# A change to a kernel

A Trainium2 kernel in raw Bass. Each change is traced through the code before it is run; then its result is given, and at the end why.

## The inputs

From the reference program:

~~~python
kernel_name = 'mk_sandwich_d1_jaxref_r8_2fe901'
~~~

The reference program's inputs, by name, type and shape:

~~~text
L0_attn_x: float32 [1, 2048, 128]
L0_attn_Wq: float32 [128, 128]
L0_attn_Wk: float32 [128, 128]
L0_attn_Wv: float32 [128, 128]
L0_attn_gq: float32 [8]
L0_attn_gk: float32 [8]
L0_attn_Wo: float32 [128, 128]
L0_attn_bo: float32 [128]
L0_attn_ln_w: float32 [128]
L0_attn_ln_b: float32 [128]
L0_ffn_ln_gamma: float32 [128]
L0_ffn_ln_beta: float32 [128]
L0_ffn_router_w: float32 [128, 8]
L0_ffn_gate_up_w: float32 [8, 128, 1024]
L0_ffn_down_w: float32 [8, 512, 128]
L0_ffn_shared_gate_up_w: float32 [128, 256]
L0_ffn_shared_down_w: float32 [128, 128]
~~~

## The kernel

This version passes the check below. Parts that the changes do not touch are left out, as marked.

~~~python
from contextlib import ExitStack
import concourse.bass as bass
from concourse import mybir
P = 128
T = 2048
D = 128
H = 16
HD = D // H
SLOTS = 4
G = 4
NG = H // G
TB = 512
SUB = TB // P
NB = T // TB
ST = T // P
E = 8
# ... lines 17 to 19 left out
NT = 15
NU = NT + 1
# ... lines 22 to 24 left out
LAG = 3
# ... lines 26 to 32 left out
I32 = mybir.dt.int32
# ... lines 34 to 41 left out
V_GROW, V_BROW = V_BO + D, V_BO + 2 * D
NCONST, NVEC = C_TILE + NT, 5 + HD + 3 * D
# ... lines 44 to 54 stand in the diff
            ("square", 2), ("turn", 1), ("tokens", 3), ("rounds", 1), ("high", 2), ("project", 3), ("rounds", 1),
            ("square", 3), ("turn", 2), ("rounds", 2), ("high", 3), ("rounds", 3), ("turn", 3)]
WIDE_FROM = 9
def score_pair(n):
# ... lines 59 to 68 stand in the diff
        def sb(name, shape, dt=F32):
            return ctx.enter_context(nc.sbuf_tensor(name, shape, dt))
        def sem(name):
            return ctx.enter_context(nc.semaphore(name))
# ... lines 73 to 77 left out
        hid_hi = sb("hid_hi", [P, LAG, TB], F16)
        hid_lo = sb("hid_lo", [P, LAG, TB], F16)
# ... lines 80 to 92 left out
        xrow = sb("xrow", [P, SUB, 2 * D], F16)
# ... lines 94 to 98 left out
        y_tok = sb("y_tok", [P, 2, SUB, D])
# ... lines 100 to 107 left out
        mv = sb("mv", [P, ST, 2])
# ... lines 109 to 119 left out
        twt = sb("twt", [P, 2, 2, SUB])
# ... lines 121 to 129 left out
        slotf = sb("slotf", [P, 2 * SUB])
# ... lines 131 to 144 stand in the diff
        def gu_in(e):
            return work[:, e * WE:e * WE + (2 * F if e < E else 2 * P)]
        def down_in(e):
# ... lines 148 to 153 stand in the diff
                return pro_ctx.enter_context(nc.sbuf_tensor(name, shape, dt))
            x_sb = scratch("x_sb", [P, ST, D])
# ... lines 156 to 168 left out
        q_out = y_tok[:].rearrange("p n s d -> p (n s d)").bitcast(F16).rearrange("p (g t) -> p g t", g=NG)
        sq = pwork[:, 6 * TB:8 * TB].rearrange("p (n d) -> p n d", d=HD)
        split = pwork[:, 8 * TB:12 * TB].bitcast(F16).rearrange(
            "p (w n s d) -> p w n s d", w=2, s=SLOTS, d=HD)
        q_dram = nc.dram_tensor("q_dram", (NB, P, NG, TB), F16).ap()
        gu_dram = nc.dram_tensor("gu_dram", (E, P, 4 * F), F16).ap()
# ... lines 175 to 181 stand in the diff
        UO = ctx.enter_context(nc.psum_tensor("UO", [P, 2, TB], F32))
        UB, OB = UO[:, 0, :], UO[:, 1, :]
# ... lines 184 to 195 left out
        xs_cleared = sem("xs_cleared")
# ... lines 197 to 205 left out
        slot_ready = sem("slot_ready")
        tile_ready = sem("tile_ready")
        row_ready = sem("row_ready")
        scattered = sem("scattered")
        tiles_in = [sem(f"tiles_in{n}") for n in range(3)]
        tile_mm = sem("tile_mm")
        tile_turned = sem("tile_turned")
        gu_loaded = [sem(f"gu_loaded{n}") for n in range(GS)]
        dn_loaded = [sem(f"dn_loaded{n}") for n in range(DS)]
        y_ready = sem("y_ready")
        y_saved = sem("y_saved")
        y_gathered = sem("y_gathered")
        setup = sem("setup")
        pro = sem("pro")
        h_ready = sem("h_ready")
        hT_mm = sem("hT_mm")
# ... lines 222 to 232 left out
        q_saved = sem("q_saved")
# ... lines 234 to 246 left out
        diff_ready = sem("diff_ready")
        twt_ready = sem("twt_ready")
        gate_mm = sem("gate_mm")
        up_mm = sem("up_mm")
        gate_clipped = sem("gate_clipped")
        prod_ready = sem("prod_ready")
        sg_ready = sem("sg_ready")
        hid_ready = sem("hid_ready")
        hid_high = sem("hid_high")
        hid_split = sem("hid_split")
        down_mm = sem("down_mm")
        out_ready = sem("out_ready")
        out_saved = sem("out_saved")
        def late(i):
            return i == NB
# ... lines 262 to 265 left out
        def shared_bank(i):
            return UB if late(i) else GB[:]
        def y_bank(i, u):
            return ((OB if u % 2 else AV[:]) if late(i) else GB[:])[:, 0:D]
# ... lines 270 to 277 left out
        def scale(n):
            return scl[:, n:n + 1]
# ... lines 280 to 285 left out
        def rsqrt(link, v, y, t):
            link(nc.vector.tensor_scalar(t.bitcast(I32), v.bitcast(I32), 1, None, ALU.logical_shift_right))
            link(nc.vector.tensor_scalar(y.bitcast(I32), t.bitcast(I32), -1.0, RSQRT_MAGIC, ALU.mult, ALU.add))
            link(nc.vector.tensor_tensor(t, y, y, ALU.mult))
            link(nc.vector.tensor_tensor(t, t, v, ALU.mult))
            link(nc.vector.scalar_tensor_tensor(out=t, in0=t, scalar=-10.0 / 3, in1=t, op0=ALU.add, op1=ALU.mult))
            link(nc.vector.scalar_tensor_tensor(out=y, in0=t, scalar=5.0, in1=y, op0=ALU.add, op1=ALU.mult))
            link(nc.vector.scalar_tensor_tensor(out=t, in0=y, scalar=-0.5 * 0.375 ** 3, in1=y, op0=ALU.mult, op1=ALU.mult))
            link(nc.vector.tensor_tensor(t, t, v, ALU.mult))
            link(nc.vector.scalar_tensor_tensor(out=y, in0=t, scalar=1.5 * 0.375, in1=y, op0=ALU.add, op1=ALU.mult))
        class Steps:
            def __init__(self, eng, s, base):
                self.eng, self.s, self.base, self.n = eng, s, base, 0
            def count(self, ins):
                self.n += 1
                ins.then_inc(self.s, 1)
            def after(self, n):
                self.eng.wait_ge(self.s, self.base + n)
# ... lines 304 to 308 left out
        def wait(eng, s, value):
            if not isinstance(value, int) or value > 0:
                eng.wait_ge(s, value)
        block = ctx.enter_context(nc.Block())
        @block.sync
        def _(sp):
# ... lines 315 to 318 left out
            sp.dma_start(x_sb[:, SUB:ST, :], x[:, SUB:ST, :]).then_inc(in_xs, 16)
# ... lines 320 to 323 left out
            sp.dma_start(xs_dram.rearrange("(n p) d -> p n d", p=P),
                         gu_ring[:].rearrange("p n d -> p (n d)")[:, 0:NT * 2 * D].rearrange("p (n d) -> p n d", d=2 * D)).then_inc(xs_cleared, 16)
            for b in range(NB):
                sp.wait_ge(qk_copied, 4 * b + 2)
                sp.dma_start(q_dram[b], q_out if b else qT[:]).then_inc(q_saved, 16)
            def stage(i, g):
                sp.wait_ge(gateb_mm, i * NG + g + 1)
                sp.wait_ge(score_mm, 2 * (i * ROUNDS + (g + 1) * ST))
                sp.dma_start(qT[:, g, :], q_dram[i + 1, :, g, :]).then_inc(q_staged[g], 16)
            def residual(i):
                wait(sp, out_ready, i - 2)
                sp.dma_start(x1[i % 2], x[:, (i - 1) * SUB:i * SUB, :]).then_inc(in_x1, 16)
            def save_weights(e):
                sp.wait_ge(weights_split, e + 1)
                sp.dma_start(gu_dram[e], gu_ring[:, e % GS, :]).then_inc(weights_saved[e % GS], 16)
# ... lines 339 to 345 stand in the diff
                sp.dma_start(gu_ring[:, m % GS, :], gu_dram[bass.ds(e, 1)].rearrange("o p n -> p (o n)")).then_inc(gu_loaded[m % GS], 16)
                if m >= DS:
                    n = m - DS
                    sp.wait_ge(down_mm, n // NT * NU + n % NT + 2)
                sp.dma_start(dn_ring[:, m % DS, :], dn_dram[bass.ds(e, 1)].rearrange("o p n -> p (o n)")).then_inc(dn_loaded[m % DS], 16)
            def load_tiles(i, n):
                t0, t1 = ((0, 2), (2, 8), (8, NT))[n]
                if n == 0:
                    sp.wait_ge(scattered, i * 2 * SUB * 16)
                    wait(sp, tile_mm, (i - 1) * NT)
# ... lines 356 to 386 stand in the diff
            stage(0, 0)
# ... lines 388 to 400 left out
            for i in range(1, NB + 1):
# ... lines 402 to 407 stand in the diff
                sp.wait_ge(q_staged[g], (NB - 1) * 16)
        @block.gpsimd
        def _(pool):
            nc.gpsimd.memset(gu_ring[:].rearrange("p n d -> p (n d)")[:, 0:NT * 2 * D], 0.0).then_inc(cleared, 1)
            for b in range(NB):
                for done, src, dst in ((hi_ready, (0, 0), HIGH_AGAIN), (lo_ready, LOW_SLOT, LOW_AGAIN)):
                    for w in (0, 1):
# ... lines 415 to 454 stand in the diff
                act.dma_start(dst[:], src).then_inc(in_const, 16)
            act.wait_ge(setup, 1)
            nc.scalar.activation(twt[:, 0, 0, 0:1], sig_bias[:], ACT.Sigmoid).then_inc(act_warm, 1)
            def transposed(b):
                act.wait_ge(hT_mm, b + 1)
                wait(act, qkv_mm, b * SUB)
                nc.scalar.activation(hT, UB, ACT.Copy).then_inc(hT_ready, 1)
            def project(b):
                if b >= 2:
                    act.wait_ge(lo_ready, 2 * b - 2)
                for j in range(SUB):
                    act.wait_ge(qkv_mm, b * SUB + j + 1)
                    nc.scalar.activation(raw[b % 2][:, j, :], (GB, OB)[j % 2][:, 0:NQKV], ACT.Copy).then_inc(raw_ready, 1)
# ... lines 468 to 470 left out
            def high_parts(b):
                act.wait_ge(unit_ready, b + 1)
                for w in (0, 1):
                    nc.scalar.activation(split[:, w, :, 0, :].rearrange("p (s h) d -> p s h d", s=SUB),
                                         heads[b % 2][:, :, w * H:(w + 1) * H, :], ACT.Copy).then_inc(hi_ready, 1)
            def turn(b):
                for n in range(4):
                    if n == 0 and b >= 2:
                        act.wait_ge(q_saved, b * 16)
                    act.wait_ge(qk_tr, b * 4 + n + 1)
                    nc.scalar.activation(*turned_bank(b, n), ACT.Copy).then_inc(qk_copied, 1)
# ... lines 482 to 501 stand in the diff
                nc.scalar.activation(twt[:, i % 2, 1, :], tdiff[:], ACT.Sigmoid).then_inc(twt_ready, 1)
            def sigmoids(i, k):
                for half in (0, 1):
                    act.wait_ge(score_mm, i * 2 * ROUNDS + 2 * k + half + 1)
                    nc.scalar.activation(
                        res[:, k % 2, 2 * half:2 * half + 2, :].rearrange("p h t -> p (h t)"),
                        score_banks(i, k, half).rearrange("p h t -> p (h t)"), ACT.Sigmoid,
                        bias=-SHARP * THRESH, scale=SHARP / (QK_SCALE * QK_SCALE)).then_inc(sig_done, 1)
            def rounds(i, experts, first=0):
                for k in range(first, ROUNDS):
                    sigmoids(i, k)
# ... lines 513 to 521 stand in the diff
                    for k in range(done, done + b):
# ... lines 523 to 528 left out
            rounds(0, False, done)
# ... lines 530 to 535 stand in the diff
                for t in turned_with(u):
# ... lines 537 to 540 left out
        def _(pe):
            pe.wait_ge(in_qkv, 16)
            pe.wait_ge(in_const, 3 * 16)
            def turn_hidden(b, turned):
                pe.wait_ge(h_ready, b * SUB + SUB)
                wait(pe, qk_copied, 4 * turned)
                wait(pe, hT_ready, b)
                for j in range(SUB):
                    mm = nc.tensor.transpose(UB[:, j * P:(j + 1) * P], tok[:, j, :], ident)
                mm.then_inc(hT_mm, 1)
            def project_qkv(b, turned):
# ... lines 552 to 554 left out
                wait(pe, qk_copied, 4 * turned)
                for j in range(SUB):
                    wait(pe, raw_ready, max(b * SUB + j - 1, 0))
# ... lines 558 to 561 left out
            def turn_qk(b, projected, tokens):
# ... lines 563 to 565 left out
                for n in range(4):
# ... lines 567 to 571 left out
                    for gg in (0, 1):
                        for j in range(SUB):
                            first = j * H + (2 * (n % 2) + gg) * G
                            mm = nc.tensor.transpose(
                                bank[:, gg * TB + j * P:gg * TB + (j + 1) * P],
                                split[:, n // 2, first:first + G, :, :].rearrange("p n s d -> p (n s d)"), id16[:, K_IDENT:K_IDENT + P])
                    mm.then_inc(qk_tr, 1)
            def scores(i, k):
# ... lines 580 to 584 left out
                for j in range(G):
                    if j % 2 == 0:
                        wait(pe, sig_done, scores_before(2 * (i * ROUNDS + k) + j // 2))
# ... lines 588 to 591 left out
                    mm = nc.tensor.matmul(banks[:, j % 2, :], kT[r, g, s * P:(s + 1) * P], qT[r, g, :], start=True, stop=True)
                    if j % 2 == 1:
                        mm.then_inc(score_mm, 1)
            def values(i, k):
                g, s = k // ST, k % ST
                if s == 0:
                    wait(pe, coll_ready, i * NG + g)
                if i == 0:
                    pe.wait_ge(vg_ready, s // SUB + 1)
                for j in range(G):
                    if j % 2 == 0:
                        pe.wait_ge(sig_done, i * 2 * ROUNDS + 2 * k + j // 2 + 1)
# ... lines 604 to 612 stand in the diff
                    pe.wait_ge(setup, 7)
                nc.tensor.matmul(GB[:], gm_a[:], qT[:, g, :], start=True, stop=False)
                nc.tensor.matmul(GB[:], gm_b[:], qT[:, g, :], start=False, stop=True).then_inc(gateb_mm, 1)
            def project_first(i, g, readers):
                if g == 0:
                    free(readers)
# ... lines 619 to 624 left out
            def project_last(i):
                pe.wait_ge(coll_ready, i * NG)
                for j in range(SUB):
                    mm = nc.tensor.matmul(GB[:, j * D:(j + 1) * D], coll[:, NG - 1, j * P:(j + 1) * P], wo_sb[:, NG - 1, :],
                                          start=False, stop=j == SUB - 1)
                mm.then_inc(proj_mm, 1)
            def turn_tokens(i):
                pe.wait_ge(n2_ready, i)
                for j in range(SUB):
                    mm = nc.tensor.transpose(GB[:, j * P:(j + 1) * P], tok[:, j, :], ident)
                mm.then_inc(n2_mm, 1)
            def route(i):
                pe.wait_ge(xn_ready, i * 3 - 2)
# ... lines 638 to 644 stand in the diff
                    for m in range(j + 1):
                        nc.tensor.matmul(GB[:, j * E:(j + 1) * E], under if m == j else ones, mask[:, m, :], start=m == 0, stop=m == j)
                for m in range(SUB):
                    mm = nc.tensor.matmul(GB[:, SUB * E:(SUB + 1) * E], ones, mask[:, m, :], start=m == 0, stop=m == SUB - 1)
                mm.then_inc(rank_mm, 1)
            def turn_tile(i, t):
                pe.wait_ge(tiles_in[tile_group(t)], i * 16)
                if t >= 2 and late(i):
                    pe.wait_ge(tile_turned, (i - 1) * NT + t - 1)
                for w in (0, 1):
                    mm = nc.tensor.transpose(tile_bank(i, t)[:, w * P:(w + 1) * P], xg[:, t, w * P:(w + 1) * P], id16[:, K_IDENT:K_IDENT + P])
                mm.then_inc(tile_mm, 1)
            def three_passes(bank, w_hi, w_lo, v_hi, v_lo, first=True, last=True):
                for n, (w, v) in enumerate(((w_hi, v_hi), (w_hi, v_lo), (w_lo, v_hi))):
                    mm = nc.tensor.matmul(bank, w, v, start=first and n == 0, stop=last and n == 2)
                return mm
            def expand(bank, u, m, w):
# ... lines 662 to 666 left out
                for c in range(FC):
                    f = slice(c * P, (c + 1) * P)
                    mm = three_passes(bank[:, f], g[:, 0, w, f], g[:, 1, w, f], v[:, 0:P], v[:, P:2 * P])
                return mm
            def gate(i, u, readers):
                n, m = (i - 1) * NU + u, (i - 1) * NT + u - 1
                free(readers)
                if u == 0:
                    pe.wait_ge(xn_ready, i * 3)
                    pe.wait_ge(weights_split, E + 1)
                else:
                    pe.wait_ge(tile_turned, m + 1)
                    pe.wait_ge(gu_loaded[m % GS], (m // GS + 1) * 16)
                expand(gate_bank(i, u), u, m, 0).then_inc(gate_mm, 1)
                return [(gate_clipped, n + 1)]
            def up(i, u, readers):
                n, m = (i - 1) * NU + u, (i - 1) * NT + u - 1
                free(readers)
                expand(up_bank(i, u), u, m, 1).then_inc(up_mm, 1)
                return [(prod_ready, n + 1)]
            def shared_out(i, readers):
                n = (i - 1) * NU
                free(readers)
# ... lines 690 to 696 stand in the diff
            def hidden_out(i, u, readers):
                n, m = (i - 1) * NU + u, (i - 1) * NT + u - 1
                free(readers)
                pe.wait_ge(hid_split, n + 1)
                pe.wait_ge(dn_loaded[m % DS], (m // DS + 1) * 16)
# ... lines 702 to 708 stand in the diff
            def turn_tiles(i, u, readers):
                free(readers)
                for t in turned_with(u):
                    turn_tile(i, t)
                return [(tile_turned, (i - 1) * NT + turned_until(u))]
            def unit_part(i, u, part, readers):
                if part == 0:
                    return gate(i, u, readers)
                if part == 2:
                    return up(i, u, readers)
                read = []
                if u > LAG:
                    read += hidden_out(i, u - LAG, readers)
                if turned_with(u):
                    read += turn_tiles(i, u, [] if u > LAG else readers)
                return read
# ... lines 725 to 731 stand in the diff
                            project_last(i)
                        if k == TURN_ROUND:
# ... lines 734 to 758 stand in the diff
                        readers = [(gateb_copied, i * NG + g + 1)]
            def late_out(i, u):
                n = (i - 1) * NU + u
                if u == 0:
                    shared_out(i, [(prod_ready, n + LAG)])
# ... lines 764 to 785 left out
            values(NB - 1, ROUNDS - 1)
# ... lines 787 to 796 stand in the diff
                    turn_tiles(NB, u, [])
                up(NB, u, ([(prod_ready, n - 1)] if u > 0 else []) + ([(y_ready, (NB - 1) * NU + 1)] if u == LAG + 1 else []))
                if u == 0:
                    turn_tiles(NB, u, [])
            for u in range(NU - LAG, NU):
                late_out(NB, u)
        @block.vector
        def _(dve):
# ... lines 805 to 807 left out
            v.memset(pause[:], 0.0).then_inc(out_saved, 16)
            s_var, s_t, s_fac = (small[:, n, :] for n in range(3))
            def stats(link, src, first=0, count=SUB):
                for j in range(count):
                    ins = v.bn_stats(bst[:, j, :], src(j))
                    if j < count - 1:
                        link.count(ins)
                    else:
                        link(ins, alone=True)
                aggregate(link, first, count)
# ... lines 818 to 824 left out
            def variance(link, out, j0, j1, second):
                e = (1.0 + EPS, EPS * EPS) if second else (1.0, EPS)
                link(v.tensor_scalar(out, mv[:, j0:j1, 1], *e, ALU.mult, ALU.add))
# ... lines 828 to 951 left out
            def rows_split(i):
                wait(dve, scattered, (i - 1) * 2 * SUB * 16)
                v.tensor_copy(xrow[:, :, 0:D], xa).then_inc(row_ready, 1)
                dve.wait_ge(row_ready, i * 2 - 1)
                v.tensor_tensor(xrow[:, :, D:2 * D], xa, xrow[:, :, 0:D], ALU.subtract).then_inc(row_ready, 1)
            def choose(i, link):
# ... lines 958 to 965 left out
                v.tensor_tensor(tdiff[:], top[:, :, 1], top[:, :, 0], ALU.subtract).then_inc(diff_ready, 1)
# ... lines 967 to 976 left out
                v.tensor_tensor(mask[:], hot[:, 0], hot[:, 1], ALU.add).then_inc(mask_ready, 1)
            def places(i, link):
# ... lines 979 to 987 left out
                link(v.scalar_tensor_tensor(out=place[:], in0=starts[:].unsqueeze(1).to_broadcast([P, SUB, E]), scalar=float(P),
                                            in1=GB[:, 0:SUB * E].rearrange("p (s e) -> p s e", s=SUB), op0=ALU.mult, op1=ALU.add))
                link(v.tensor_tensor(picked[:], hot[:], place[:].unsqueeze(1).to_broadcast([P, 2, SUB, E]), ALU.mult))
                link(v.tensor_reduce(slotf[:], picked[:].rearrange("p n s e -> p (n s) e"), AX_X, ALU.add))
                v.tensor_copy(slot[:, i % 2, :], slotf[:]).then_inc(slot_ready, 1)
# ... lines 993 to 1010 stand in the diff
            def hidden_low(i, u):
# ... lines 1012 to 1041 stand in the diff
                elif part == 1:
                    if not late(i):
                        for t in turned_with(u):
# ... lines 1045 to 1051 stand in the diff
                else:
                    hidden(i, u, 2)
# ... lines 1054 to 1086 left out
            def split_weights(e):
                if e < E:
                    gu_to, dn_to = gu_ring[:, e % GS, :], dn_ring[:, e % GS, :]
                    if e == 0:
                        dve.wait_ge(xs_cleared, 16)
# ... lines 1092 to 1100 left out
                for n, (s, to, src) in enumerate(((S_W, gu_to, gu_in(e)), (S_D, dn_to, down_in(e)))):
                    w = to.shape[1] // 2
                    link.after(hi[n])
                    ins = v.scalar_tensor_tensor(out=to[:, w:2 * w], in0=src, scalar=scale(s), in1=to[:, 0:w],
                                                 op0=ALU.mult, op1=ALU.subtract)
                    if n == 0:
# ... lines 1107 to 1129 stand in the diff
                v.tensor_scalar(gate_q[:], GB[:], 1.0 / QK_SCALE, None, ALU.mult).then_inc(gateb_copied, 1)
            def rounds(i, experts):
                for k in range(ROUNDS):
                    if experts:
                        if k == OUT_ROUND:
                            attention_out(i, link)
                        if k == TURN_ROUND:
                            expert_in(i)
# ... lines 1138 to 1157 stand in the diff
                        if k == BOUND_ROUND:
# ... lines 1159 to 1163 left out
                    if k % ST == 0 and k > 0:
                        collapse(i, k // ST - 1)
                    elif k == 0 and i > 0:
# ... lines 1167 to 1172 stand in the diff
            collapse(NB - 1, NG - 1)
# ... lines 1174 to 1176 left out
            rows_scaled(NB, link)
# ... lines 1178 to 1192 stand in the diff
    f = np.float32
# ... lines 1194 to 1218 left out
def kernel(**inputs):
# ... lines 1220 to 1225 left out
    for name, a in _layout(inputs).items():
        a = _np.ascontiguousarray(a)
        arrays[f"in_{name}"] = a
        args.append(nc.dram_tensor(f"in_{name}", a.shape, _mybir.dt.from_np(a.dtype), kind="ExternalInput").ap())
    args.append(nc.dram_tensor("out_0", (P, ST, D), _mybir.dt.float32, kind="ExternalOutput").ap())
# ... lines 1231 to 1234 left out
~~~

## The check

Each version is built for the chip and then run in the instruction-level simulator with its race detector on. The run must end, and the outputs must be finite and agree with the reference within bounds. A version can fail by a data race, a semaphore race, a deadlock, NaN or inf, wrong values, a read of memory that it has not written, or a refusal by the build. The simulator fills memory that was never written with NaN and refuses most reads of bytes that still belong to an earlier tile.

## Change 1, to the kernel above

~~~diff
--- before.py
+++ after.py
@@ -44,11 +44,13 @@
 K_IDENT, K_UNDER, K_ONES = 0, P, 2 * P
 S_X, S_W, S_D, S_HI, S_LO, S_SIG, S_PROD, S_OUT, S_GAM, S_BET, S_RX = range(11)
 X_TOP, HID_BITS = 14, 22
-OUT_ROUND, TURN_ROUND, ROUTE_ROUND, RANK_ROUND, SHARED_ROUND = 1, 8, 9, 11, 14
-SUM_ROUND, FINISH_ROUND = 17, 19
-FIRST_UNIT, LAST_UNIT = 22, 57
-PROJECT_ROUND = LAST_UNIT + LAG + 1
-GATE_ROUNDS = (ST - 1, 2 * ST - 1, 3 * ST - 1, LAST_UNIT + LAG)
+OUT_ROUND, TURN_ROUND, ROUTE_ROUND, RANK_ROUND = 1, 8, 9, 11
+FINISH_ROUND = 36
+FIRST_PART, LAST_PART = 22, 60
+CARRIED = (10, 12, 13, 14, 15, 16, 17, 18, 19)
+SHARED_PARTS = {0: 17, 2: 20, 1: 21}
+PROJECT_ROUND = LAST_PART + 1
+GATE_ROUNDS = (ST - 1, 2 * ST - 1, 3 * ST - 1, LAST_PART)
 MAX_ROUND, BOUND_ROUND, SCALE_ROUND, SPLIT_ROUND = 17, 26, 29, 33
 PROLOGUE = [("tokens", 0), ("project", 0), ("square", 0), ("tokens", 1), ("project", 1), ("high", 0),
             ("square", 1), ("turn", 0), ("tokens", 2), ("rounds", 1), ("high", 1), ("project", 2),
@@ -59,10 +61,15 @@
     return (n - 2 * WIDE_FROM) % 3 if n >= 2 * WIDE_FROM else n % 2
 def scores_before(n):
     return max([m + 1 for m in range(max(n - 40, 0), n) if score_pair(m) == score_pair(n)], default=0)
-def unit_round(u, part):
-    if u == 0:
-        return (SHARED_ROUND, FIRST_UNIT - 1, SHARED_ROUND + 1)[part]
-    return FIRST_UNIT + (3 * (u - 1) + part) * (LAST_UNIT + 1 - FIRST_UNIT) // (3 * NT)
+PARTS = [(u, part) for u in range(1, NU) for part in (0, 1, 2)] + [(u, 1) for u in range(NU, NU + LAG)]
+CARRIED_PARTS = PARTS[LAST_PART + 1 - FIRST_PART:]
+def parts_in(i, k):
+    parts = [(i - 1, *CARRIED_PARTS[n])
+             for n, at in enumerate(CARRIED) if at == k and i > 1]
+    parts += [(i, 0, part) for part, at in SHARED_PARTS.items() if at == k]
+    if FIRST_PART <= k <= LAST_PART:
+        parts.append((i, *PARTS[k - FIRST_PART]))
+    return parts if i > 0 else []
 def build(nc, x, wqkv, vecs, consts, ident16, wo, router, gu, down, out):
     ctx = ExitStack()
     with ctx:
@@ -131,14 +138,14 @@
         slot = sb("slot", [P, 2, 2 * SUB], U32)
         over = sb("over", [P, NT, E])
         tilef = sb("tilef", [P, NT])
-        tile_e = sb("tile_e", [P, NT], I32)
+        tile_e = sb("tile_e", [P, 2, NT], I32)
         work = sb("work", [P, E * WE + 3 * P])
         gate_c = [work[:, n * TB:(n + 1) * TB] for n in (0, 1)]
         prod = [work[:, n * TB:(n + 1) * TB] for n in (2, 3)]
         sg = [work[:, n * TB:(n + 1) * TB] for n in (4, 5)]
         hid = [work[:, n * TB:(n + 1) * TB] for n in (6, 7)]
         x1 = [work[:, n * TB:(n + 1) * TB].rearrange("p (s d) -> p s d", s=SUB) for n in (8, 9)]
-        acc, result, xa = [work[:, n * TB:(n + 1) * TB].rearrange("p (s d) -> p s d", s=SUB) for n in (10, 11, 12)]
+        result, xa, *acc = [work[:, n * TB:(n + 1) * TB].rearrange("p (s d) -> p s d", s=SUB) for n in (11, 12, 10, 22)]
         xnT = work[:, 13 * TB:14 * TB]
         y_out = work[:, 14 * TB:14 * TB + NT * D].rearrange("p (n d) -> p n d", d=D)
         xg = work[:, 18 * TB:18 * TB + NT * D].bitcast(F16).rearrange("p (n d) -> p n d", d=2 * D)
@@ -148,6 +155,7 @@
             return work[:, e * WE + 2 * F:(e + 1) * WE] if e < E else work[:, e * WE + 2 * P:e * WE + 3 * P]
         kT = sb("kT", [P, NG, T], F16)
         res = sb("res", [P, 2, G, TB])
+        y_last = res[:, 0, 0:2, :].rearrange("p n (s d) -> p n s d", d=D)
         NQK = 2 * SUB * H
         with ExitStack() as pro_ctx:
             def scratch(name, shape, dt=F32):
@@ -175,7 +183,7 @@
         dn_dram = nc.dram_tensor("dn_dram", (E, P, 2 * FC * D), F16).ap()
         bound_dram = nc.dram_tensor("bound_dram", (P * 3,), F32).ap()
         xs_dram = nc.dram_tensor("xs_dram", (NT * P, 2 * D), F16).ap()
-        ys_dram = nc.dram_tensor("ys_dram", (NT * P, D), F32).ap()
+        ys_dram = [nc.dram_tensor(f"ys_dram{n}", (NT * P, D), F32).ap() for n in (0, 1)]
         S = ctx.enter_context(nc.psum_tensor("S", [P, G, TB], F32))
         AV = ctx.enter_context(nc.psum_tensor("AV", [P, TB], F32))
         GB = ctx.enter_context(nc.psum_tensor("GB", [P, TB], F32))
@@ -339,7 +347,7 @@
                 sp.dma_start(dn_dram[e], dn_ring[:, e % GS, :]).then_inc(weights_saved[e % GS], 16)
             def load_weights(i, t):
                 m = (i - 1) * NT + t
-                e = sp.value_load(tile_e[0:1, t:t + 1], min_val=0, max_val=E - 1)
+                e = sp.value_load(tile_e[0:1, i % 2, t:t + 1], min_val=0, max_val=E - 1)
                 if m >= GS:
                     n = m - GS
                     sp.wait_ge(up_mm, n // NT * NU + n % NT + 2)
@@ -356,31 +364,36 @@
                 sp.dma_start(xg[:, t0:t1, :], xs_dram[t0 * P:t1 * P, :].rearrange("(n p) d -> p n d", p=P)).then_inc(tiles_in[n], 16)
             def save_y(i, t):
                 if t == 0:
-                    wait(sp, y_gathered, (i - 1) * 2 * SUB * 16)
+                    wait(sp, y_gathered, (i - 2) * 2 * SUB * 16)
                 sp.wait_ge(y_ready, (i - 1) * NU + t + 2)
-                sp.dma_start(ys_dram[t * P:(t + 1) * P, :], y_out[:, t, :]).then_inc(y_saved, 16)
+                sp.dma_start(ys_dram[i % 2][t * P:(t + 1) * P, :], y_out[:, t, :]).then_inc(y_saved, 16)
             def save_result(i):
                 sp.wait_ge(out_ready, i)
                 sp.dma_start(out[:, (i - 1) * SUB:i * SUB, :], result).then_inc(out_saved, 16)
             def experts(i, attention):
                 staged = 0
                 sp.wait_ge(tile_ready, i)
-                load_weights(i, 0)
-                load_weights(i, 1)
+                for t in range(3):
+                    load_weights(i, t)
+                    if i > 1:
+                        save_y(i - 1, NT - 5 + t)
+                if i > 1:
+                    save_y(i - 1, NT - 2)
                 load_tiles(i, 0)
+                if i > 1:
+                    save_y(i - 1, NT - 1)
                 load_tiles(i, 1)
                 load_tiles(i, 2)
-                if i > 1:
-                    save_result(i - 1)
-                for t in range(2, NT):
-                    while attention and (staged + 1) * ST < unit_round(t - 1, 0):
+                for t in range(3, NT):
+                    while attention and (staged + 1) * ST < FIRST_PART + 3 * (t - 3) + 2:
                         stage(i, staged)
                         staged += 1
                     load_weights(i, t)
                     if t >= 6:
                         save_y(i, t - 6)
-                for t in range(NT - 6, NT):
-                    save_y(i, t)
+                    if t == 11 and 1 < i < NB:
+                        save_result(i - 1)
+                save_y(i, NT - 6)
                 for g in range(staged, NG if attention else 0):
                     stage(i, g)
             sp.wait_ge(q_saved, 16 * NB)
@@ -402,6 +415,9 @@
                 experts(i, i < NB - 1)
                 if i < NB:
                     residual(i + 1)
+            for t in range(NT - 5, NT):
+                save_y(NB, t)
+            save_result(NB - 1)
             save_result(NB)
             sp.wait_ge(out_saved, 16 * (NB + 1))
             for g in range(NG):
@@ -415,40 +431,56 @@
                         pool.wait_ge(done, b * 2 + w + 1)
                         nc.gpsimd.tensor_scalar(split[:, w, :, dst[w], :], split[:, w, :, src[w], :], 1.0, 0.0,
                                                 ALU.mult, ALU.add).then_inc(repeated, 1)
-            def scatter(i):
-                pool.wait_ge(slot_ready, i)
-                pool.wait_ge(row_ready, i * 2)
+            def scatter(i, pairs):
+                if pairs[0] == 0:
+                    pool.wait_ge(slot_ready, i)
+                    pool.wait_ge(row_ready, i * 2)
+                    if i == 1:
+                        pool.wait_ge(xs_cleared, 16)
+                    for n in range(3):
+                        wait(pool, tiles_in[n], (i - 1) * 16)
+                for n in pairs:
+                    nc.gpsimd.indirect_dma_start(
+                        xs_dram, bass.IndirectOffsetOnAxis(ap=slot[:, i % 2, n:n + 1], axis=0),
+                        xrow[:, n % SUB, :], None).then_inc(scattered, 16)
+            def gather(i, pairs):
+                if pairs[0] == 0:
+                    pool.wait_ge(y_saved, i * NT * 16)
+                    if i == 1:
+                        pool.wait_ge(q_saved, NB * 16)
+                    if not late(i):
+                        wait(pool, out_ready, i - 1)
+                for n in pairs:
+                    nc.gpsimd.indirect_dma_start(
+                        (y_last if late(i) else y_tok)[:, n // SUB, n % SUB, :], None, ys_dram[i % 2],
+                        bass.IndirectOffsetOnAxis(ap=slot[:, i % 2, n:n + 1], axis=0)).then_inc(y_gathered, 16)
+            def product(i, u):
+                n = (i - 1) * NU + u
+                pool.wait_ge(prod_ready, n + 1)
+                pool.wait_ge(sg_ready, n + 1)
+                if n >= 2:
+                    pool.wait_ge(hid_split, n - 1)
+                nc.gpsimd.tensor_tensor(hid[u % 2], prod[u % 2], sg[u % 2], ALU.mult).then_inc(hid_ready, 1)
+            for i in range(1, NB + 1):
                 if i == 1:
-                    pool.wait_ge(xs_cleared, 16)
-                for n in range(3):
-                    wait(pool, tiles_in[n], (i - 1) * 16)
-                for n in (0, 1):
-                    for j in range(SUB):
-                        nc.gpsimd.indirect_dma_start(
-                            xs_dram, bass.IndirectOffsetOnAxis(ap=slot[:, i % 2, n * SUB + j:n * SUB + j + 1], axis=0),
-                            xrow[:, j, :], None).then_inc(scattered, 16)
-            def gather(i):
-                pool.wait_ge(y_saved, i * NT * 16)
-                if i == 1:
-                    pool.wait_ge(q_saved, NB * 16)
-                wait(pool, out_ready, i - 1)
-                for n in (0, 1):
-                    for j in range(SUB):
-                        nc.gpsimd.indirect_dma_start(
-                            y_tok[:, n, j, :], None, ys_dram,
-                            bass.IndirectOffsetOnAxis(ap=slot[:, i % 2, n * SUB + j:n * SUB + j + 1], axis=0)).then_inc(y_gathered, 16)
-            for i in range(1, NB + 1):
-                if i > 1:
-                    gather(i - 1)
-                scatter(i)
-                for u in range(NU):
-                    n = (i - 1) * NU + u
-                    pool.wait_ge(prod_ready, n + 1)
-                    pool.wait_ge(sg_ready, n + 1)
-                    if n >= 2:
-                        pool.wait_ge(hid_split, n - 1)
-                    nc.gpsimd.tensor_tensor(hid[u % 2], prod[u % 2], sg[u % 2], ALU.mult).then_inc(hid_ready, 1)
-            gather(NB)
+                    scatter(i, range(8))
+                elif late(i):
+                    scatter(i, range(8))
+                    product(i - 1, NU - 2)
+                    product(i - 1, NU - 1)
+                else:
+                    scatter(i, (0, 1, 2, 3))
+                    product(i - 1, NU - 2)
+                    scatter(i, (4, 5))
+                    product(i - 1, NU - 1)
+                    scatter(i, (6, 7))
+                for u in range(NU if late(i) else NU - 2):
+                    product(i, u)
+                    if late(i) and 1 <= u <= 2 * SUB:
+                        gather(i - 1, (u - 1,))
+                    elif 1 < i < NB and 1 <= u <= SUB:
+                        gather(i - 1, (2 * u - 2, 2 * u - 1))
+            gather(NB, range(8))
         @block.scalar
         def _(act):
             for dst, src in ((const_sb, consts), (vec_sb, vecs), (id16, ident16)):
@@ -482,20 +514,19 @@
             def silu(i, c):
                 n = (i - 1) * NU + c
                 act.wait_ge(gate_clipped, n + 1)
-                if c >= 2:
+                if n >= 2:
                     act.wait_ge(hid_ready, n - 1)
                 nc.scalar.activation(sg[c % 2], gate_c[c % 2], ACT.Sigmoid, scale=scale(S_SIG)).then_inc(sg_ready, 1)
             def tile_copied(i, t):
                 act.wait_ge(tile_mm, (i - 1) * NT + t + 1)
-                if t >= 3:
-                    act.wait_ge(up_mm, (i - 1) * NU + t - 1)
+                act.wait_ge(up_mm, (i - 1) * NU + t - 1 if t >= 3 else (i - 2) * NU + t + NT - 1)
                 nc.scalar.activation(xT[:, t % 3, :], tile_bank(i, t), ACT.Copy).then_inc(tile_turned, 1)
             def hidden_high(i, c):
                 n = (i - 1) * NU + c
                 act.wait_ge(hid_ready, n + 1)
-                if c >= LAG:
+                if n >= LAG:
                     act.wait_ge(down_mm, n - LAG + 1)
-                nc.scalar.activation(hid_hi[:, c % LAG], hid[c % 2], ACT.Copy).then_inc(hid_high, 1)
+                nc.scalar.activation(hid_hi[:, n % LAG], hid[c % 2], ACT.Copy).then_inc(hid_high, 1)
             def top_weights(i):
                 act.wait_ge(diff_ready, i)
                 nc.scalar.activation(twt[:, i % 2, 0, :], tdiff[:], ACT.Sigmoid, scale=-1.0).then_inc(twt_ready, 1)
@@ -513,9 +544,9 @@
                     if experts:
                         if k == ROUTE_ROUND:
                             top_weights(i)
-                        for u in range(NU):
-                            if unit_round(u, 0) == k:
-                                silu(i, u)
+                        for j, u, part in parts_in(i, k):
+                            if part == 0:
+                                silu(j, u)
             done = 0
             for what, b in PROLOGUE:
                 if what == "rounds":
@@ -530,6 +561,9 @@
             for i in range(1, NB):
                 rounds(i, True)
             top_weights(NB)
+            for u, part in CARRIED_PARTS:
+                if part == 0:
+                    silu(NB - 1, u)
             for u in range(NU + 1):
                 if u < NU:
                     silu(NB, u)
@@ -604,9 +638,6 @@
                     mm = nc.tensor.matmul(AV[32 * j:32 * j + HD, :], vg[:, s, G * g + j, :], res[:, k % 2, j, :],
                                           start=s == 0, stop=s == ST - 1)
                 mm.then_inc(av_mm, 1)
-            def free(readers):
-                for s, value in readers:
-                    wait(pe, s, value)
             def gate_rows(i, g, readers):
                 free(readers)
                 if i == 0 and g == 0:
@@ -638,7 +669,11 @@
                 for j in range(SUB):
                     mm = nc.tensor.matmul(GB[:, j * E:(j + 1) * E], xnT[:, j * P:(j + 1) * P], rws[:], start=True, stop=True)
                 mm.then_inc(router_mm, 1)
-            def rank(i):
+            def free(readers):
+                for s, value in readers:
+                    wait(pe, s, value)
+            def rank(i, readers):
+                free(readers)
                 pe.wait_ge(mask_ready, i)
                 under, ones = id16[:, K_UNDER:K_UNDER + P], id16[:, K_ONES:K_ONES + P]
                 for j in range(SUB):
@@ -690,7 +725,7 @@
                 pe.wait_ge(hid_split, n + 1)
                 for j in range(SUB):
                     t = slice(j * P, (j + 1) * P)
-                    mm = three_passes(shared_bank(i)[:, j * D:(j + 1) * D], hid_hi[:, 0, t], hid_lo[:, 0, t],
+                    mm = three_passes(shared_bank(i)[:, j * D:(j + 1) * D], hid_hi[:, n % LAG, t], hid_lo[:, n % LAG, t],
                                       dn_shared[:, 0:D], dn_shared[:, D:2 * D])
                 mm.then_inc(down_mm, 1)
                 return [(y_ready, n + 1)]
@@ -702,7 +737,7 @@
                 w = dn_ring[:, m % DS, :].rearrange("p (h c d) -> p h c d", h=2, c=FC)
                 for c in range(FC):
                     t = slice(c * P, (c + 1) * P)
-                    mm = three_passes(y_bank(i, u), hid_hi[:, u % LAG, t], hid_lo[:, u % LAG, t], w[:, 0, c, :], w[:, 1, c, :],
+                    mm = three_passes(y_bank(i, u), hid_hi[:, n % LAG, t], hid_lo[:, n % LAG, t], w[:, 0, c, :], w[:, 1, c, :],
                                       c == 0, c == FC - 1)
                 mm.then_inc(down_mm, 1)
                 return [(y_ready, n + 1)]
@@ -725,7 +760,7 @@
             def rounds(i, experts, first=0):
                 readers = [(gateb_copied, i * NG)] if experts else [(qk_copied, 4 * NB)]
                 for k in range(first, ROUNDS):
-                    parts = [(u, part) for u in range(NU) for part in (0, 1, 2) if experts and unit_round(u, part) == k]
+                    parts = parts_in(i, k)
                     scores(i, k)
                     if experts:
                         if k == OUT_ROUND:
@@ -734,25 +769,22 @@
                             turn_tokens(i)
                         if k == ROUTE_ROUND:
                             route(i)
+                            readers = [(diff_ready, i)]
                         if k == RANK_ROUND:
-                            rank(i)
+                            rank(i, readers)
                             readers = [(slot_ready, i)]
-                        if LAST_UNIT < k <= LAST_UNIT + LAG:
-                            readers = hidden_out(i, NU - LAG + k - LAST_UNIT - 1, readers)
-                    for u, part in parts[:1]:
-                        readers = unit_part(i, u, part, readers)
+                    for j, u, part in parts[:1]:
+                        readers = unit_part(j, u, part, readers)
                     if PROJECT_ROUND <= k < PROJECT_ROUND + NG - 1:
                         project_first(i, k - PROJECT_ROUND, readers)
                     if k > 0:
                         values(i, k - 1)
                     elif i > 0:
                         values(i - 1, ROUNDS - 1)
-                    if (LAG, 1) in parts[:1]:
+                    if (i, LAG, 1) in parts:
                         readers = shared_out(i, readers)
-                    for u, part in parts[1:]:
-                        readers = unit_part(i, u, part, readers)
-                        if (u, part) == (LAG, 1):
-                            readers = shared_out(i, readers)
+                    for j, u, part in parts[1:]:
+                        readers = unit_part(j, u, part, readers)
                     if k in GATE_ROUNDS:
                         g = GATE_ROUNDS.index(k)
                         gate_rows(i, g, readers)
@@ -787,10 +819,13 @@
             project_last(NB)
             turn_tokens(NB)
             route(NB)
-            rank(NB)
+            rank(NB, [(diff_ready, NB)])
+            readers = [(slot_ready, NB)]
+            for u, part in CARRIED_PARTS:
+                readers = unit_part(NB - 1, u, part, readers)
             for u in range(NU):
                 n = (NB - 1) * NU + u
-                gate(NB, u, [(slot_ready, NB)] if u == 0 else [(gate_clipped, n - 1)] if u >= 2 else [])
+                gate(NB, u, readers if u == 0 else [(gate_clipped, n - 1)] if u >= 2 else [])
                 if u >= LAG:
                     late_out(NB, u - LAG)
                 if u > 0:
@@ -993,18 +1028,18 @@
                 link(v.tensor_tensor(over[:], const_sb[:, C_TILE:C_TILE + NT].unsqueeze(2).to_broadcast([P, NT, E]),
                                      ends[:].unsqueeze(1).to_broadcast([P, NT, E]), ALU.is_ge))
                 link(v.tensor_reduce(tilef[:], over[:], AX_X, ALU.add))
-                v.tensor_scalar(tile_e[:], tilef[:], float(E - 1), None, ALU.min).then_inc(tile_ready, 1)
+                v.tensor_scalar(tile_e[:, i % 2, :], tilef[:], float(E - 1), None, ALU.min).then_inc(tile_ready, 1)
             def hidden(i, u, part):
                 n = (i - 1) * NU + u
                 if part == 0:
                     dve.wait_ge(gate_mm, n + 1)
-                    if u >= 2:
+                    if n >= 2:
                         dve.wait_ge(sg_ready, n - 1)
                     v.tensor_scalar(gate_c[u % 2], gate_bank(i, u), scale(S_HI), scale(S_LO), ALU.min, ALU.max).then_inc(gate_clipped, 1)
                 else:
                     dve.wait_ge(up_mm, n + 1)
                     dve.wait_ge(gate_clipped, n + 1)
-                    if u >= 2:
+                    if n >= 2:
                         dve.wait_ge(hid_ready, n - 1)
                     v.scalar_tensor_tensor(out=prod[u % 2], in0=gate_c[u % 2], scalar=scale(S_PROD), in1=up_bank(i, u),
                                            op0=ALU.mult, op1=ALU.mult).then_inc(prod_ready, 1)
@@ -1012,30 +1047,28 @@
                 n = (i - 1) * NU + u
                 if not late(i):
                     dve.wait_ge(hid_ready, n + 1)
-                    if u >= LAG:
+                    if n >= LAG:
                         dve.wait_ge(down_mm, n - LAG + 1)
-                    v.tensor_copy(hid_hi[:, u % LAG], hid[u % 2]).then_inc(hid_high, 1)
+                    v.tensor_copy(hid_hi[:, n % LAG], hid[u % 2]).then_inc(hid_high, 1)
                 dve.wait_ge(hid_high, n + 1)
-                v.tensor_tensor(hid_lo[:, u % LAG], hid[u % 2], hid_hi[:, u % LAG], ALU.subtract).then_inc(hid_split, 1)
+                v.tensor_tensor(hid_lo[:, n % LAG], hid[u % 2], hid_hi[:, n % LAG], ALU.subtract).then_inc(hid_split, 1)
             def tile_copied(i, t):
                 dve.wait_ge(tile_mm, (i - 1) * NT + max(t + 1, 2))
-                if t >= 3:
-                    dve.wait_ge(up_mm, (i - 1) * NU + t - 1)
+                if t >= 3 or i > 1:
+                    dve.wait_ge(up_mm, (i - 1) * NU + t - 1 if t >= 3 else (i - 2) * NU + t + NT - 1)
                 v.tensor_copy(xT[:, t % 3, :], tile_bank(i, t)).then_inc(tile_turned, 1)
             def outputs(i, u):
                 dve.wait_ge(down_mm, (i - 1) * NU + u + 1)
                 if u == 0:
-                    v.tensor_scalar(acc, shared_bank(i).rearrange("p (s d) -> p s d", s=SUB), scale(S_OUT), None, ALU.mult).then_inc(y_ready, 1)
+                    v.tensor_scalar(acc[i % 2], shared_bank(i).rearrange("p (s d) -> p s d", s=SUB), scale(S_OUT), None, ALU.mult).then_inc(y_ready, 1)
                     return
                 if u == 1:
                     wait(dve, y_saved, (i - 1) * NT * 16)
                 v.tensor_scalar(y_out[:, u - 1, :], y_bank(i, u), scale(S_OUT), None, ALU.mult).then_inc(y_ready, 1)
             def drain(i, n):
-                if late(i) and n < 2:
+                if n < 2:
                     hidden_low(i, NU - 2 + n)
                 outputs(i, NU - LAG + n)
-                if not late(i) and n < 2:
-                    hidden_low(i, NU - 2 + n)
             def unit_part(i, u, part):
                 if part == 0:
                     hidden(i, u, 0)
@@ -1045,7 +1078,7 @@
                             tile_copied(i, t)
                         if u > LAG:
                             outputs(i, u - LAG)
-                    if u >= 2:
+                    if 2 <= u < NU + 2:
                         hidden_low(i, u - 2)
                     if u == LAG or u > LAG and late(i):
                         outputs(i, u - LAG)
@@ -1107,23 +1140,27 @@
                         link.count(ins)
                     else:
                         ins.then_inc(weights_split, 1)
-            def sum_up(i, link):
-                dve.wait_ge(y_gathered, i * 2 * SUB * 16)
-                for n in (0, 1):
+            def finish(i, link, step):
+                y = y_last if late(i) else y_tok
+                if step in (0, 1):
+                    dve.wait_ge(y_gathered, i * 2 * SUB * 16)
                     for j in range(SUB):
-                        link.count(v.scalar_tensor_tensor(out=acc[:, j, :], in0=y_tok[:, n, j, :], scalar=twt[:, i % 2, n, j:j + 1],
-                                                          in1=acc[:, j, :], op0=ALU.mult, op1=ALU.add))
+                        link.count(v.scalar_tensor_tensor(out=acc[i % 2][:, j, :], in0=y[:, step, j, :], scalar=twt[:, i % 2, step, j:j + 1],
+                                                          in1=acc[i % 2][:, j, :], op0=ALU.mult, op1=ALU.add))
                     link.after(link.n)
-                stats(link, lambda j: acc[:, j, :])
-            def finish(i, link):
-                variance(link, s_var, 0, SUB, False)
-                rsqrt(link, s_var, s_fac, s_t)
-                for j in range(SUB):
-                    link.count(v.tensor_scalar(acc[:, j, :], acc[:, j, :], mv[:, j, 0:1], s_fac[:, j:j + 1],
-                                               ALU.subtract, ALU.mult))
-                link.after(link.n)
-                dve.wait_ge(out_saved, i * 16)
-                v.tensor_tensor(result, acc, x1[i % 2], ALU.add).then_inc(out_ready, 1)
+                if step == 2:
+                    stats(link, lambda j: acc[i % 2][:, j, :])
+                if step == 3:
+                    variance(link, s_var, 0, SUB, False)
+                    rsqrt(link, s_var, s_fac, s_t)
+                if step == 4:
+                    for j in range(SUB):
+                        link.count(v.tensor_scalar(acc[i % 2][:, j, :], acc[i % 2][:, j, :], mv[:, j, 0:1], s_fac[:, j:j + 1],
+                                                   ALU.subtract, ALU.mult))
+                    link.after(link.n)
+                if step == 5:
+                    dve.wait_ge(out_saved, i * 16)
+                    v.tensor_tensor(result, acc[i % 2], x1[i % 2], ALU.add).then_inc(out_ready, 1)
             def gates(i, g):
                 dve.wait_ge(gateb_mm, i * NG + g + 1)
                 wait(dve, coll_ready, i * NG + g)
@@ -1138,20 +1175,12 @@
                         if k == ROUTE_ROUND:
                             choose(i, link)
                             rows_scaled(i, link)
+                        if k == RANK_ROUND:
                             rows_split(i)
-                        if k == RANK_ROUND:
                             places(i, link)
                             shared_in(i)
-                        if k == SUM_ROUND and i > 1:
-                            sum_up(i - 1, link)
-                        if k == FINISH_ROUND and i > 1:
-                            finish(i - 1, link)
-                        for u in range(NU):
-                            for part in (0, 1, 2):
-                                if unit_round(u, part) == k:
-                                    unit_part(i, u, part)
-                        if LAST_UNIT < k <= LAST_UNIT + LAG:
-                            drain(i, k - LAST_UNIT - 1)
+                        for j, u, part in parts_in(i, k):
+                            unit_part(j, u, part)
                     else:
                         if MAX_ROUND <= k < MAX_ROUND + E + 1:
                             weight_max(k - MAX_ROUND)
@@ -1167,6 +1196,8 @@
                         collapse(i - 1, NG - 1)
                     if k in GATE_ROUNDS:
                         gates(i, GATE_ROUNDS.index(k))
+                    if i > 1 and FINISH_ROUND <= k < FINISH_ROUND + 6:
+                        finish(i - 1, link, k - FINISH_ROUND)
             rounds(0, False)
             for i in range(1, NB):
                 rounds(i, True)
@@ -1178,15 +1209,16 @@
             rows_split(NB)
             places(NB, link)
             shared_in(NB)
-            sum_up(NB - 1, link)
-            finish(NB - 1, link)
+            for u, part in CARRIED_PARTS:
+                unit_part(NB - 1, u, part)
             for u in range(NU):
                 for part in (0, 2, 1) if u == 0 else (0, 1, 2):
                     unit_part(NB, u, part)
             for n in range(LAG):
                 drain(NB, n)
-            sum_up(NB, link)
-            finish(NB, link)
+            for i in (NB - 1, NB):
+                for step in range(6):
+                    finish(i, link, step)
 def _layout(inputs):
     import numpy as np
     a = {k[3:]: np.asarray(v) for k, v in inputs.items()}
~~~

### Trace

1. Hunks in order.
- Constants: SHARED_ROUND, SUM_ROUND and LAST_UNIT go; FIRST_PART 22, LAST_PART 60, CARRIED and SHARED_PARTS arrive; FINISH_ROUND becomes 36.
- `unit_round` is replaced by PARTS and `parts_in`.
- `tile_e` gains a parity axis. `acc` becomes two buffers, work slots 10 and 22.
- `y_last` views `res[:, 0, 0:2]`. `ys_dram` becomes two tensors.
- SP: `tile_e` parity, `save_y` waits for gathers of i-2, `experts` is reordered, tail saves are added.
- Pool: scatter and gather take pair ranges; the late gather drops its `out_ready` wait; products are interleaved.
- ACT: thresholds use n, slots use n % LAG, rounds follow `parts_in`, carried silus are added.
- PE: `free` moves, `rank` takes readers, rounds follow `parts_in`, and the tail runs carried parts.
- DVE: matching thresholds, `sum_up` folds into a six-step `finish`, `rows_split` moves to round 11.

2. The part list. PARTS has 45 + 3 = 48 entries; rounds 22..60 take 39, leaving 9: (14,0),(14,1),(14,2),(15,0),(15,1),(15,2),(16,1),(17,1),(18,1). CARRIED has 9 rounds, so each is placed. Gates of block i-1 fall at rounds 10 and 14 and gate (i,0) at 17. Ups fall at 13, 16 and 20. Counts n = (i-1)*16+u therefore rise in order on every engine.

3. Does each unit get its low half and output once? DVE `if 2 <= u < NU + 2` gives lows 12, 13, 14, 15 for u = 14..17 and none at 18. Outputs u-3 are 11..15. PE `hidden_out` 12 at (15,1) needs low 12, which DVE makes at (14,1). `turned_with(16..18)` is in left-out lines; its value there is not shown.

4. Ring slots. With n % LAG, unit (2,0) has n = 16, slot 1, last used by n = 13; the wait is `down_mm >= n-LAG+1` = 14, which covers n = 13. `hid`, `prod` and `gate_c` use u % 2, and NU = 16 is even, so parity runs on across blocks. For xT, tile 0 of block i waits `(i-2)*NU + NT-1` = 14 for i = 2, which is unit 13, tile 12, slot 0. These agree.

5. SP order in experts(2). The loop issues weights 0, save 10, weights 1, save 11, weights 2, save 12, save 13, tiles. Does weight 2 wait on something that needs the tiles? GS is left out. The stage bound `FIRST_PART + 3 * (t - 3) + 2` is the round of the up for tile t-3, which suggests a ring of three; weight 2 would then wait on up (1,15), round 16, before any tile of block 2. Tiles are first needed from unit (2,0) part 1, round 21. Save 14 needs the output at (18,1), round 19. No cycle shows. In block 1 tiles 0..9 are saved, then 10..14 next block: fifteen.

6. Pool against that order. Block 2 runs scatter 0..3, product (1,14), scatter 4,5, product (1,15), scatter 6,7. Product (1,15) needs the up at round 16 and slots come from round 11, so nothing circles. `gather(i-1)` follows product (i,1) and waits `y_saved` 240*(i-1). Can save_y(i,0) meet that count early? DVE `outputs` at u = 1 first does `wait(dve, y_saved, (i - 1) * NT * 16)`, and save_y(i,0) needs the resulting y_ready, so the count is already complete.

7. GB handovers. After `route`, readers are `[(diff_ready, i)]`, and the carried gate at round 10 may rewrite GB on that alone. Whether `choose` reads GB after its `diff_ready` line lies in left-out lines. `rank` frees its readers and also waits `mask_ready`. At round 60 `gate_rows` takes readers from (13,2), and project_first starts at 61.

8. Buffers. Slot 22 of work is columns 11264..11775; xg ends at 18*512+1920 = 11136, so there is no overlap. Old weight input there is read before `weights_split` reaches E+1, which gate u = 0 awaits, and DVE's acc write follows down_mm. `acc[i % 2]` for block 4 is slot 10, last used by finish(2) in block 3 on DVE itself. `slot` parity: places(3) overwrites slot[1] after finish(1) awaited its gathers.

9. y_last. Its writer is gather(4), after `y_saved` 960. That implies the last y_ready of block 4, hence down_mm, which PE issued after `values(NB - 1, ROUNDS - 1)`. The TensorEngine page of the Trainium skill states that matmuls start and end in program order, so reads of `res` are over. The shape [P,2,4,128] fits eight pairs.

10. y_gathered, block by block. gather(2) waits `out_ready` 1, and finish(1) raised that only after DVE passed `y_gathered >= 128`. So no increment of gather(2) precedes completion of gather(1). gather(3) waits `out_ready` 2, likewise after 256. These waits are met by one set of increments only, and SP's save_y(4,0) wait of 256 is covered too.

11. gather(4) has `if not late(i): wait(pool, out_ready, i - 1)`, so it waits only on `y_saved`. Who then waits for 384 before gather(4) starts? SP waits 256 at most. DVE's wait of 384 is in finish(3), now run after `drain`: `for i in (NB - 1, NB): for step in range(6)`. The y_ready that lets SP finish the saves comes from drain, before that wait. Pool itself never waits on y_gathered. So no printed line orders completion of gather(3) before gather(4) issues.

12. The consequence. Sixteen DMAs, eight of gather(3) and eight of gather(4), may be in flight on one semaphore while DVE executes `wait_ge(y_gathered, 384)`. The Trainium skill's DMA page states that two DMAs through one queue are not ordered and that in-flight DMAs sharing a semaphore can fill each other's count. The early +1s of gather(4) can meet 384 while a row of gather(3) is still landing in y_tok. In time gather(3) starts much earlier, so values would likely come out right, but the ordering is absent. Elsewhere the code gives concurrent streams separate semaphores (`tiles_in`, `q_staged`, `gu_loaded`), which matches a strict detector.

13. Remaining places. `save_result`: blocks 1 and 2 inside experts(2) and (3), then 3 and 4 at the tail; finish(4) waits `out_saved` 64, memset plus three results. out_ready 1 comes at round 41, before SP's t = 11 point near round 48. `finish` steps at 36..41 share `mv` and `small` with work at rounds 1 and 9 only, as far as printed.

14. Weighing. Schedules, rings and saves line up. The one open order is the 384 wait against the increments of gather(4), present on every run as a missing edge. A data race on y_tok would stem from the same gap but is reported through the semaphore first. Lesser doubts are the unseen `choose` and `turned_with` lines. The forecast is a semaphore race.

Verdict before the run: it fails with a semaphore race (chance of passing: 23 in 100).

### Result

The version failed with a semaphore race.

~~~text
SemaphoreRace: Pool (I-2054) increments semaphore 141:y_gathered from 384 to 400 and is not ordered after DVE (I-12294)'s wait for it >= 384, which can be met by Pool (I-1973) (incremented it to 272), Pool (I-1980) (incremented it to 288), Pool (I-1987) (incremented it to 304), Pool (I-1994) (incremented it to 320), Pool (I-2001) (incremented it to 336), Pool (I-2008) (incremented it to 352), Pool (I-2015) (incremented it to 368), Pool (I-2022) (incremented it to 384) and also by Pool (I-1980) (incremented it to 288), Pool (I-1987) (incremented it to 304), Pool (I-1994) (incremented it to 320), Pool (I-2001) (incremented it to 336), Pool (I-2008) (incremented it to 352), Pool (I-2015) (incremented it to 368), Pool (I-2022) (incremented it to 384) and this update: on hardware the wait may pass after either.
~~~

## Trying a fix

Steps 11 and 12 found this fault. Pool I-1973 to I-2022 carry gather(3) from 272 to 384; I-2054 is the first DMA of gather(4), reaching 400, unordered against the 384 wait of DVE I-12294 in finish(3). The late gather needs the earlier count complete.

~~~diff
--- before.py
+++ after.py
@@ -451,4 +451,6 @@
                     if not late(i):
                         wait(pool, out_ready, i - 1)
+                    else:
+                        pool.wait_ge(y_gathered, (i - 1) * 2 * SUB * 16)
                 for n in pairs:
                     nc.gpsimd.indirect_dma_start(
~~~

Pool now waits for 3 * 8 * 16 = 384 before any DMA of gather(4), so all its increments follow those that DVE counts. The eight DMAs of gather(3) are already issued on Pool, so the wait needs nothing behind it and y_last keeps its use. Earlier gathers are ordered through out_ready. The main remaining risk is a second fault in left-out lines or in the long tail, which the first report may have hidden. Chance of passing: 83 in 100.

The patched version passed the check.

The run confirms that the added wait closes the reported race and that no fault shows behind it; the patched version was not run on a chip. It cures the fault, since gather(4) cannot issue until gather(3)'s rows have landed. It gives up the overlap of the two. Dropping `if not late(i)` would also serve, but would hold gather(4) behind finish(3). "from 272 to 384" should start at 256: I-1973 "incremented it to 272".

## Why change 1 failed

A wait for a count is safe from a later increment that is ordered after the wait, or after the increments it counts; this is the simulator's rule for such waits. `wait(pool, out_ready, i - 1)` gave the first order between each gather and the one before it; the change drops that wait for gather(4). A chip could be harmed: the DMA page of the Trainium skill says that a wait on a semaphore shared by two DMAs in flight can pass early, here with a row of `y_tok` stale.

The trace in hindsight. The forecast was right, by the right cause. Step 13 says "`finish` steps at 36..41 share `mv` and `small` with work at rounds 1 and 9 only, as far as printed"; the bodies of `attention_out`, `expert_in` and `rows_scaled`, which run at rounds 1, 8 and 9, are left out, so the printed lines do not settle it. Step 5 guessed GS from the stage bound, and step 7 left `choose` open. The patched version keeps both and passes.

To carry over. When a change removes or narrows a wait before DMAs that count on a shared semaphore, check that each later increment is still ordered after the consumer's wait for the earlier count, or after the increments which that wait counts; otherwise the later DMAs can fill that count.
